# A change to a kernel

A Trainium2 kernel in raw Bass. Each change is traced through the code before it is run; then its result is given, and at the end why.

## The inputs

From the reference program:

~~~python
kernel_name = 'mk_gnn_resnorm_d4_gnn_r64_6934a2'
~~~

The reference program's inputs, by name, type and shape:

~~~text
x: float32 [100000, 64]
src: int32 [50000]
dst: int32 [50000]
edge_weight: float32 [50000]
edge_weight1: float32 [50000, 1]
L0_gnn_W0: float32 [6, 64, 128]
L0_gnn_b0: float32 [128]
L0_gnn_W1: float32 [6, 128, 64]
L0_gnn_b1: float32 [64]
L1_gnn_W_sl: float32 [64, 64]
L1_gnn_b_sl: float32 [64]
L1_gnn_W_sr: float32 [64, 64]
L1_gnn_Wg_l: float32 [64, 256]
L1_gnn_bg_l: float32 [256]
L1_gnn_Wg_r: float32 [64, 256]
L1_gnn_bg_r: float32 [256]
L1_gnn_att: float32 [4, 64]
L1_gnn_b_gat: float32 [64]
L1_gnn_gamma: float32 [64]
L1_gnn_beta: float32 [64]
L2_gnn_W: float32 [64, 64]
L2_gnn_root: float32 [64, 64]
L2_gnn_bias: float32 [64]
L3_gnn_W: float32 [64, 256]
L3_gnn_att_src: float32 [4, 64]
L3_gnn_att_dst: float32 [4, 64]
L3_gnn_bias: float32 [256]
L3_gnn_dense_w: float32 [256, 64]
L3_gnn_dense_b: float32 [64]
~~~

## The kernel

This version passes the check below. Parts that the changes do not touch are left out, as marked.

~~~python
import concourse.bass as bass
from concourse import mybir
from concourse.alu_op_type import AluOpType as ALU
from contextlib import ExitStack
F32 = mybir.dt.float32
I32 = mybir.dt.int32
ACT = mybir.ActivationFunctionType
AX = mybir.AxisListType
N = 100000
E = 50000
D = 64
HID = 128
HOPS = 5
HEADS = 4
P = 128
# ... lines 16 to 41 left out
        self.steps = steps
# ... lines 43 to 68 left out
def bass_gnn_resnorm(nc, x, src, dst, edge_weight, edge_weight1, W0, b0, W1, b1, W_sl, b_sl, W_sr, Wg_l, bg_l,
# ... lines 70 to 94 left out
    PS = [stack.enter_context(nc.psum_tensor(f"bank{b}", [P, 512], F32)) for b in range(8)]
    ident = sb(stack, "ident", [P, P])
# ... lines 97 to 118 left out
    wts = {}
    for n in ("bd_sl", "bd_sr", "bd_gmean", "bd_l2w", "bd_l2root", "bd_l3", "center", "mean"):
        wts[n] = sb(stack, n, [P, P])
    for n, shape in (("w00", [P, 2, P]), ("w10", [P, 2, P]), ("w0pair", [P, HOPS + 1, P]), ("w1cat", [P, HOPS + 1, D]),
# ... lines 123 to 125 left out
        wts[n] = sb(stack, n, shape)
# ... lines 127 to 129 left out
    def weights():
        chain, loaded, spread = sem("chain", 67), sem("weights_loaded", 0), sem("weights_spread", 0)
        with ExitStack() as ctx:
# ... lines 133 to 160 left out
            def load_weights(e):
# ... lines 162 to 164 left out
                for q, (lo, hi) in enumerate(((0, D), (D, P))):
                    put(wts["bd_sl"][lo:hi, lo:hi], W_sl)
                    put(wts["bd_sr"][lo:hi, lo:hi], W_sr)
                    put(wts["bd_l2w"][lo:hi, lo:hi], L2W)
                    put(wts["bd_l2root"][lo:hi, lo:hi], L2root)
                    put(wts["w00"][lo:hi, q, :], W0[0, :, :])
                    put(wts["w10"][:, q, lo:hi], W1[0, :, :])
                    for n, v in (("b1", b1), ("bsl", b_sl), ("gamma", gamma), ("beta", beta), ("bl2", L2bias)):
                        put(wts["v_" + n][lo:hi, :], col(v))
                    put(t_bg[lo:hi, :], bg_l.rearrange("(h p) -> p h", h=HEADS))
                    put(t_bb[lo:hi, 0:1], col(b_gat))
                    put(t_bb[lo:hi, 1:2], col(dense_b))
                    put(t_gl[lo:hi, :], Wg_l)
                put(wts["v_b0"][:, :], col(b0))
                for lo in (0, D):
                    put(wts["w0pair"][lo:lo + D, :, :], W0.rearrange("k f m -> f k m"))
# ... lines 181 to 188 left out
                for lo in (0, D):
                    put(t_gr[lo:lo + D, :], Wg_r)
# ... lines 191 to 203 left out
            with nc.Block() as block:
# ... lines 205 to 225 left out
                def _(e):
                    e.wait_ge(*chain(3))
                    e.affine_select(out=ident[:], in_=ident[:], compare_op=ALU.not_equal, fill=1.0, base=0,
# ... lines 229 to 232 left out
                def _(e):
                    e.wait_ge(*chain(5))
                    for h in range(HEADS):
                        m = e.transpose(PS[0][0:D, h * D:(h + 1) * D], t_w3[:, h * D:(h + 1) * D], ident[0:D, 0:D])
# ... lines 237 to 246 left out
                    for i, w in enumerate(squares):
                        e.wait_ge(*chain(15 + 4 * i))
                        e.transpose(PS[0][:, 0:P], w, ident[:]).then_inc(chain.handle, 1)
# ... lines 250 to 255 left out
                    for h in range(HEADS):
                        e.transpose(PS[2][0:D, h * D:(h + 1) * D], t_gl[0:D, h * D:(h + 1) * D], ident[0:D, 0:D])
                        m = e.transpose(PS[3][0:D, h * D:(h + 1) * D], t_gr[0:D, h * D:(h + 1) * D], ident[0:D, 0:D])
# ... lines 259 to 265 left out
                def _(e):
# ... lines 267 to 277 left out
                    e.memset(ident[:], 0.0).then_inc(chain.handle, 1)
# ... lines 279 to 303 left out
                    e.tensor_tensor(wts["center"][:], wts["center"][:], ident[:], ALU.add).then_inc(chain.handle, 1)
                    e.wait_ge(*chain(14))
                    e.tensor_tensor(wts["bd_l3"][:], wts["bd_l3"][:], ident[:], ALU.add).then_inc(chain.handle, 1)
# ... lines 307 to 328 left out
        def __init__(self, ctx, tag, steps, rounds, banks, names, outs, held=None, loads=1, wide=()):
# ... lines 330 to 349 left out
    def turn_tensor(e, W, r, n, src_ap, loaded=False):
        yield W.n(r, n)
        for l in W.lanes(r):
# ... lines 353 to 355 left out
            for q in range(4):
                m = e.transpose(W.bank[l][0][:, q * P:(q + 1) * P], src_ap(l, q), ident[:])
# ... lines 358 to 365 left out
    def unturn_vector(e, W, r, n, b, u=0):
# ... lines 367 to 377 left out
    def unturn_parts_tensor(e, W, r, n, name, w):
        yield W.n(r, n)
        for l in W.lanes(r):
            e.wait_ge(*W.at(r, l, n))
            for q in range(4):
                two = W.buf[name][l][:, q * P:(q + 1) * P]
                e.matmul(W.bank[l][1][:, q * 4 * HEADS:(q + 1) * 4 * HEADS], two, wts[w][:], start=True, stop=True)
                m = e.transpose(W.bank[l][0][:, q * P:(q + 1) * P], two, ident[:])
            m.then_inc(W.chain[l].handle, 1)
    def unturn_parts_vector(e, W, r, n, b, keep=None):
# ... lines 388 to 404 left out
    def act(e, W, r, n, o, i_, func, b=None, v=None, scale=1.0):
# ... lines 406 to 418 left out
            e.scalar_tensor_tensor(W.b(o, l), W.b(a, l), s, W.b(b, l), o0, o1).then_inc(W.chain[l].handle, 1)
    def tt(e, W, r, n, o, a, b, op):
        yield W.n(r, n)
        for l in W.lanes(r):
            e.wait_ge(*W.at(r, l, n))
            e.tensor_tensor(W.b(o, l), W.b(a, l), W.b(b, l), op).then_inc(W.chain[l].handle, 1)
    def norm_tensor(e, W, r, n, y, centred=False):
        if not centred:
            yield from mm(e, W, r, n, 1, [(wts["center"][:], y)])
            n += 1
        yield from mm(e, W, r, n + 1, 0, [(wts["mean"][:], "tmp")])
    def norm_scalar(e, W, r, n, y, centred=False):
        if centred:
            yield from act(e, W, r, n, "tmp", y, ACT.Square)
        else:
            yield from act(e, W, r, n + 1, "tmp", None, ACT.Square, b=1)
            n += 1
        yield from act(e, W, r, n + 2, "tmp", None, ACT.Ln, b=0, v=eps_col)
        yield from act(e, W, r, n + 3, "tmp", "tmp", ACT.Exp, scale=-0.5)
    def norm_vector(e, W, r, n, o, y, centred=False, affine=False):
        n += 4 if centred else 5
        yield W.n(r, n)
        for l in W.lanes(r):
            e.wait_ge(*W.at(r, l, n))
            c = W.b(y, l) if centred else W.bank[l][1][:, :]
            e.tensor_tensor(W.b(o, l), c, W.b("tmp", l), ALU.mult).then_inc(W.chain[l].handle, 1)
        if affine:
            yield W.n(r, n + 1)
            for l in W.lanes(r):
                e.wait_ge(*W.at(r, l, n + 1))
                e.tensor_scalar(W.b(o, l), W.b(o, l), wts["v_gamma"][:, 0:1], wts["v_beta"][:, 0:1],
                                ALU.mult, ALU.add).then_inc(W.chain[l].handle, 1)
    def gat_scalar(e, W, r, n):
        yield from act(e, W, r, n, "a", None, ACT.Identity, b=1, v=wts["v_bg"])
        yield from norm_scalar(e, W, r, n + 1, "a", True)
        yield from act(e, W, r, n + 8, "b", "b", ACT.Exp)
        yield from norm_scalar(e, W, r, n + 11, "a")
    def gat_tensor(e, W, r, n):
        yield from norm_tensor(e, W, r, n + 1, "a", True)
        yield from norm_tensor(e, W, r, n + 11, "a")
    def gat_vector(e, W, r, n, o, xT):
        yield from norm_vector(e, W, r, n + 1, "a", "a", True, True)
        yield W.n(r, n + 7)
        for l in W.lanes(r):
            e.wait_ge(*W.at(r, l, n + 7))
            e.tensor_scalar(W.b("b", l), W.b("a", l), 0.0, None, ALU.min).then_inc(W.chain[l].handle, 1)
        yield from stt(e, W, r, n + 9, "a", "a", 0.0, "b", ALU.max, ALU.add)
        yield from stt(e, W, r, n + 10, "a", "a", -1.0, xT, ALU.add, ALU.add)
        yield from norm_vector(e, W, r, n + 11, o, "a")
    def stores_end(e, W):
        for l in range(len(W.bank)):
            for b, n in enumerate(W.outs):
                e.wait_ge(*W.stored[b][l](16 * n * W.mine[l]))
    T0, H, Y, N1, U1, U2, GM, U3, N3, U4, L3, U5, DENSE_STEPS = 0, 2, 5, 9, 15, 18, 20, 38, 42, 48, 50, 57, 59
    DENSE_LANES = 3
    def node_rows(b):
        return b * BLOCK, min(P, (N - b * BLOCK) // K8)
    def dense_load(e, W, r):
        at, n = node_rows(DENSE_LANES * r + W.place)
        e.dma_start(W.buf["in"][0][0:n, :], x[at:at + n * K8, :].rearrange("(p k) d -> p (k d)", k=K8)
                    ).then_inc(W.loaded[0].handle, 16)
    def dense_sync(e, W, lo, hi):
        def into(tab):
            def rows_at(l, r):
                at, n = node_rows(DENSE_LANES * r + W.place)
                return tab[at:at + n * K8, :].rearrange("(p k) d -> p (k d)", k=K8), n
            return rows_at
        if lo == 0:
            yield W.n(0, 0)
            dense_load(e, W, 0)
        for r in range(lo, hi):
            if r + 1 < W.rounds:
                yield W.n(r, T0 + 1)
                e.wait_ge(*W.at(r, 0, T0 + 1))
                dense_load(e, W, r + 1)
            for b, n, tab in ((0, U1 + 3, x1), (1, U2 + 2, hh), (2, U3 + 3, x2), (3, U4 + 2, x3), (0, U5 + 2, out)):
                yield from unturn_sync(e, W, r, n, b, into(tab))
    def turn_and_mm(e, W, r, n, name, w):
        yield W.n(r, n)
        e.wait_ge(*W.at(r, 0, n))
# ... lines 499 to 504 stand in the diff
            yield W.n(r, H)
            e.wait_ge(*W.at(r, 0, H))
            e.matmul(W.bank[0][1][:, :], wts["w00"][:, 0, :], W.b("xT", 0), start=True, stop=True)
            e.matmul(W.bank[0][0][:, :], wts["w00"][:, 1, :], W.b("xT", 0), start=True, stop=True).then_inc(W.chain[0].handle, 1)
            yield from mm(e, W, r, Y, 1, [(wts["w10"][:, 0, :], "a"), (wts["w10"][:, 1, :], "b")])
            yield from norm_tensor(e, W, r, N1, "a")
            yield from turn_and_mm(e, W, r, U1, "yT", wts["bd_sr"][:])
            yield from unturn_parts_tensor(e, W, r, U2, "a", "lpair")
            yield from mm(e, W, r, GM, 1, [(wts["bd_gmean"][:], "a")])
            yield from gat_tensor(e, W, r, GM + 1)
            yield from turn_and_mm(e, W, r, U3, "xT", wts["bd_l2root"][:])
            yield from norm_tensor(e, W, r, N3, "a")
            yield from unturn_parts_tensor(e, W, r, U4, "yT", "g3pair")
            yield from mm(e, W, r, L3, 1, [(wts["bd_l3"][:], "yT")])
            yield from norm_tensor(e, W, r, L3 + 2, "a", True)
            yield from turn_tensor(e, W, r, U5, piece(W, "xT"))
    def dense_scalar(e, W, lo, hi):
        for r in range(lo, hi):
            yield from turn_scalar(e, W, r, T0, "xT")
            yield W.n(r, H + 1)
            e.wait_ge(*W.at(r, 0, H + 1))
            e.activation(W.b("a", 0), W.bank[0][1][:, :], ACT.Identity, bias=wts["v_b0"][:, 0:1])
            e.activation(W.b("b", 0), W.bank[0][0][:, :], ACT.Identity, bias=wts["v_b0"][:, 0:1]).then_inc(W.chain[0].handle, 1)
            yield from act(e, W, r, Y + 1, "a", None, ACT.Identity, b=1, v=wts["v_b1"])
            yield from norm_scalar(e, W, r, N1, "a")
            yield from act(e, W, r, U1 + 1, "a", None, ACT.Identity, b=1, v=wts["v_bsl"])
            yield from gat_scalar(e, W, r, GM + 1)
            yield from act(e, W, r, U3 + 1, "a", None, ACT.Relu, b=1, v=wts["v_bl2"])
            yield from norm_scalar(e, W, r, N3, "a")
            yield from act(e, W, r, L3 + 1, "a", None, ACT.Identity, b=1, v=wts["v_bl3"])
            yield from norm_scalar(e, W, r, L3 + 2, "a", True)
    def dense_vector(e, W, lo, hi):
        for r in range(lo, hi):
            yield W.n(r, H + 2)
            e.wait_ge(*W.at(r, 0, H + 2))
            for o in "ab":
                m = e.scalar_tensor_tensor(W.b(o, 0), W.b(o, 0), 0.01, W.b(o, 0), ALU.mult, ALU.max)
            m.then_inc(W.chain[0].handle, 1)
            yield from stt(e, W, r, Y + 2, "a", "a", 0.01, "a", ALU.mult, ALU.max)
            yield from tt(e, W, r, Y + 3, "a", "a", "xT", ALU.add)
            yield from norm_vector(e, W, r, N1, "yT", "a")
            yield from unturn_vector(e, W, r, U1, 0)
            yield from unturn_parts_vector(e, W, r, U2, 1)
            yield from gat_vector(e, W, r, GM + 1, "xT", "yT")
            yield from unturn_vector(e, W, r, U3, 2)
            yield from tt(e, W, r, N3 - 1, "a", "a", "xT", ALU.add)
            yield from norm_vector(e, W, r, N3, "yT", "a")
            yield from unturn_parts_vector(e, W, r, U4, 3)
            yield from norm_vector(e, W, r, L3 + 2, "xT", "a", True)
            yield from unturn_vector(e, W, r, U5, 0, 1)
    ring, of_first, weighted, sums = [], [], [], []
    def stage_buffers(ctx):
        ring[:] = [sb(ctx, f"gathered{i}", [P, K8, XW]) for i in range(RING)]
        of_first[:] = [sb(ctx, f"of_first{i}", [P, K8, D]) for i in range(2)]
        weighted[:] = [sb(ctx, f"weighted{i}", [P, K8, D]) for i in range(2)]
        sums[:] = [sb(ctx, f"sums{i}", [P, K8, D]) for i in range(3)]
    heads_bank = PS[4]
    def columns(tab, g, base=0):
        return tab[base:base + RP, :].rearrange("(p c) d -> p c d", c=C)[:, g * K8:(g + 1) * K8, :]
    def in_slots(n, per):
        return [sum(per(g) for g in range(i, NG, n)) for i in range(n)]
    class Stage:
        def __init__(self, table, top, index, weight, kind, k=0):
            self.table, self.top, self.index, self.weight, self.kind, self.k = table, top, index, weight, kind, k
            self.placed = kind == "placed"
            self.gathered = [sem(f"gathered{i}", 16 * n) for i, n in enumerate(in_slots(RING, tiles))]
            self.fed, self.headed = sem("first_fed", NG), sem("first_added", NG)
            self.weighed, self.summed = sem("weighed", NG if weight is not None else 0), sem("summed", T)
            self.carried, self.fixed = sem("carried", 1), sem("fixed", 1)
            self.normed = sem("normed", 2 * NG if self.placed else 0)
            self.added = sem("added", NG if kind in ("up", "mean") else 0)
            if kind in ("placed", "hop", "up"):
                self.stored = [sem(f"rows_stored{i}", 16 * n) for i, n in enumerate(in_slots(3, lambda g: 1))]
        def gathered_of(self, g):
            return self.gathered[g % RING](16 * (K8 * (g // RING) + tiles(g)))
        def rows_of(self, g):
            lo = 2 if self.placed else 0
            return ring[g % RING][:, 0:tiles(g), lo:lo + D]
        def ended(self, g):
            return self.fixed(1) if g == NG - 1 else self.summed((g + 1) * K8)
# ... lines 585 to 598 left out
    def stage_tensor(e, st, g, before):
# ... lines 600 to 603 left out
        e.matmul(heads_bank[:, 0:n], ident[:], of_first[g % 2][:].rearrange("p k d -> p (k d)")[:, 0:n],
# ... lines 605 to 645 left out
        r, W = g // MEAN_LANES, lanes[g % MEAN_LANES]
# ... lines 647 to 690 left out
    def own_tensor(e, W, r, n):
        for a in range(2):
# ... lines 693 to 707 left out
            for l in W.lanes(r):
                e.wait_ge(*W.at(r, l, m + 4))
                for q in range(4):
                    i = e.transpose(W.bank[l][1][:, q * HEADS:(q + 1) * HEADS], W.buf["lin"][l][0:HEADS, q * P:(q + 1) * P],
                                    ident[0:HEADS, 0:HEADS])
# ... lines 713 to 734 left out
    def paced_sums(e, st, g, s, s_before, steps, lo, hi):
        for k in range(tiles(g)):
            sum_vector(e, st, g, k, s, s_before)
            steps.to(lo + (hi - lo) * (k + 1) // K8)
# ... lines 739 to 745 left out
        steps = mean_steps(lambda W: mean_sync(e, W, kind, into), lanes)
# ... lines 747 to 750 left out
        for W in lanes:
            stores_end(e, W)
    def means_tensor(e, st, lanes, kind):
        steps = mean_steps(lambda W: mean_tensor(e, W, st, kind), lanes)
# ... lines 755 to 762 left out
        steps = mean_steps(lambda W: mean_vector(e, W, kind), lanes)
# ... lines 764 to 775 left out
    def main():
        with ExitStack() as ctx:
# ... lines 778 to 802 left out
            V = {n: i + 1 for i, n in enumerate(
                "cleared floats masks tests scans links turned ends carry filled sums counts over kept rooted roots "
                "rounded".split())}
            iv = sem("index_vector", len(V))
# ... lines 807 to 841 left out
            def early_steps(of, e):
                return Staggered([of(e, W, 0, EARLY) for W in dense], APART)
            def late_steps(of, e):
                return Staggered([of(e, W, EARLY, W.rounds) for W in dense], APART)
# ... lines 846 to 853 left out
            def place_gpsimd(e):
                e.wait_ge(*iv(V["rounded"]))
# ... lines 856 to 863 left out
            def conv_turn(e, g, m):
# ... lines 865 to 871 left out
                for q in range(4):
                    t = e.transpose(PS[n % 2][:, q * P:(q + 1) * P], two[:, q * P:(q + 1) * P], ident[:])
# ... lines 874 to 971 left out
            with nc.Block() as block:
                @block.gpsimd
                def _(e):
                    e.wait_ge(*iv(V["cleared"]))
# ... lines 976 to 991 left out
                def _(e):
                    e.wait_ge(*iv(V["cleared"]))
# ... lines 994 to 1015 left out
                    steps = early_steps(dense_sync, e)
                    x_in(0)
                    x_in(1)
                    for g in range(NG):
                        for b in (2 * g, 2 * g + 1):
                            if b + 2 < DB:
                                x_in(b + 2)
                            x_out(b)
                        i = g % RING
                        e.wait_ge(*xc_got[i](16 * K8 * (g // RING + 1)))
                        e.dma_start(columns(xc, g), ring[i][:, :, 0:D]).then_inc(xc_put[i].handle, 16)
                        steps.to(early(g - 1))
                    for g in range(NG):
                        steps.to(early(NG + g - 1))
                    for n, st in enumerate(hops):
                        for g in range(NG):
                            e.wait_ge(*st.ended(g))
                            e.dma_start(columns(hop[n + 1], g), sums[g % 3][:]).then_inc(st.stored[g % 3].handle, 16)
                            steps.to(early((2 + n) * NG + g - 1))
                    steps.end()
                    def cat_load(g):
                        if g >= 2:
                            e.wait_ge(*conv["turned"](6 * (g - 1)))
                        for m in range(HOPS):
                            e.dma_start(cat[g % 2][:, m, :, :], columns(hop[m], g)).then_inc(cat_in[g % 2].handle, 16)
                    def y_store(g):
                        e.wait_ge(*conv["out_a"](4 * (g + 1)))
                        e.wait_ge(*conv["out_v"](4 * (g + 1)))
                        for k in range(HOPS + 1):
                            e.dma_start(columns(ytab[k], g), ybuf[g % 2][:, k, :, :]).then_inc(y_put[g % 2].handle, 16)
                    for i in range(3):
                        e.wait_ge(*hops[-1].stored[i](16 * in_slots(3, lambda g: 1)[i]))
                    cat_load(0)
                    for g in range(1, NG):
                        cat_load(g)
                        if g >= 2:
                            y_store(g - 2)
                    y_store(NG - 2)
                    y_store(NG - 1)
                    for i in range(2):
                        e.wait_ge(*y_put[i](16 * (HOPS + 1) * in_slots(2, lambda g: 1)[i]))
                    steps = late_steps(dense_sync, e)
                    for n, st in enumerate(ups):
                        def y_load(g):
                            if g >= 3 and st.k:
                                e.wait_ge(*st.added(g - 2))
                            elif g >= 3:
                                e.wait_ge(*x1v(7 * (g - 3) + 4))
                            elif n:
                                e.wait_ge(*ups[n - 1].added(NG))
                            e.dma_start(y_in[g % 3], columns(ytab[st.k], g)).then_inc(y_got[n][g % 3].handle, 16)
                            if st.k == 0:
                                e.dma_start(xc_in[g % 3], columns(xc, g)).then_inc(xc_in_got[g % 3].handle, 16)
                        y_load(0)
                        y_load(1)
                        for g in range(NG):
                            if g + 2 < NG:
                                y_load(g + 2)
                            if st.k:
                                e.wait_ge(*st.added(g + 1))
                                e.dma_start(columns(utab[st.k], g), o_buf[g % 3]).then_inc(st.stored[g % 3].handle, 16)
                                steps.to(late(n * NG + g - 1))
                            elif g:
                                e.wait_ge(*st.added(g))
                                e.dma_start(columns(x1, g - 1, CB), o_buf[(g - 1) % 3]).then_inc(st.stored[(g - 1) % 3].handle, 16)
                        if st.k == 0:
                            e.wait_ge(*st.added(NG))
                            e.dma_start(columns(x1, NG - 1, CB), o_buf[(NG - 1) % 3]).then_inc(st.stored[(NG - 1) % 3].handle, 16)
                        elif st.k == 1:
                            steps.end()
                    for W in dense:
                        stores_end(e, W)
                    for i in range(3):
                        e.wait_ge(*ups[-1].stored[i](16 * in_slots(3, lambda g: 1)[i]))
                @block.tensor
                def _(e):
                    e.wait_ge(*iv(V["masks"]))
                    e.matmul(PS[5][:, 0:P], ones[:], diag[:], start=True, stop=True).then_inc(it.handle, 1)
                    e.wait_ge(*iv(V["links"]))
                    e.transpose(PS[6][:, 0:P], link[:], ident[:]).then_inc(it.handle, 1)
# ... lines 1096 to 1102 stand in the diff
                        for g in range(NG):
                            if g:
                                stage_tensor(e, st, g - 1, hops[n - 1] if n else None)
                            steps.to(early((2 + n) * NG + g - 0.2))
                        stage_tensor(e, st, NG - 1, None)
                        carry_tensor(e, st, sums[(NG - 1) % 3])
                    steps.end()
                    for W in dense:
                        e.wait_ge(*W.at(EARLY - 1, 0, DENSE_STEPS))
                    for g in range(1, NG):
                        stage_tensor(e, top, g - 1, hops[-1])
                        if g == NG - 1:
                            stage_tensor(e, top, g, None)
                            carry_tensor(e, top, cat[g % 2][:, HOPS, :, :])
                        conv_tensor(e, g - 1)
                    conv_tensor(e, NG - 1)
# ... lines 1119 to 1125 stand in the diff
                                stage_tensor(e, st, g - 1, ups[n - 1] if n else top)
                            if st.k:
                                steps.to(late(n * NG + g - 0.2))
                        stage_tensor(e, st, NG - 1, None)
                        carry_tensor(e, st, sums[(NG - 1) % 3])
                    steps.end()
                @block.scalar
                def _(e):
                    e.wait_ge(*iv(V["kept"]))
                    e.activation(r_[:, 0:T], r_[:, 0:T], ACT.Sqrt).then_inc(ia.handle, 1)
                    e.preload_act_table_set("natural_log_exp_and_others")
                    steps = early_steps(dense_scalar, e)
                    steps.end()
                    for g in range(NG):
                        conv_scalar(e, g)
                    conv_out_scalar(e, NG - 1)
                    steps = late_steps(dense_scalar, e)
                    steps.end()
                    for g in range(NG):
                        e.wait_ge(*x1v(7 * g + 7))
                        e.activation(q_buf[g % 2], v_buf[g % 2], ACT.Square).then_inc(squared.handle, 1)
                        e.wait_ge(*spread_(g + 1))
                        e.activation(rs[g % 2][:], mu[g % 2][:], ACT.Ln, bias=eps_col[:, 0:1], scale=1.0 / D).then_inc(lned.handle, 1)
                        e.wait_ge(*lned(g + 1))
                        e.activation(rs[g % 2][:], rs[g % 2][:], ACT.Exp, scale=-0.5).then_inc(rooted.handle, 1)
                @block.vector
                def _(e):
                    e.memset(dsti[:], NO_NODE)
                    e.memset(srci[:], 0)
                    e.memset(w[:], 0.0)
                    e.memset(dnexti[:], -1)
                    e.memset(one, 1.0)
                    for i in range(RING):
                        e.memset(ring[i][:], 0.0)
                    for i in range(3):
                        e.memset(xs[i][:, :, 0].bitcast(I32), ABSENT)
                        e.memset(xs[i][:, :, 1], 0.0)
                    e.memset(go[:], 0.0)
                    e.memset(nsame[:], 0.0).then_inc(iv.handle, 1)
                    e.wait_ge(*counted_(2))
                    e.wait_ge(*dst_in(48))
                    e.wait_ge(*rest_in(80))
                    e.tensor_copy(d, dsti[:])
                    e.tensor_copy(dn, dnexti[:])
                    e.tensor_copy(ipt, iot[0])
                    e.tensor_copy(irest, iot[1]).then_inc(iv.handle, 1)
                    e.wait_ge(*iv(V["floats"]))
                    n = slice(0, T)
                    e.tensor_tensor(go[:, 1:T], d[:, 1:T], d[:, 0:T - 1], ALU.is_equal)
                    e.tensor_tensor(nsame[:, 0:T - 1], d[:, 0:T - 1], d[:, 1:T], ALU.is_equal)
                    e.tensor_scalar(first[:], d, d[:, 0:1], None, ALU.is_equal)
                    e.tensor_scalar(final[:], d, d[:, T - 1:T], None, ALU.is_equal)
                    e.tensor_tensor(contn, dn, d[:, T - 1:T], ALU.is_equal)
                    e.tensor_scalar(diag[:], ident[:], d[:, 0:1], None, ALU.mult).then_inc(iv.handle, 1)
                    e.wait_ge(*iv(V["masks"]))
                    e.tensor_scalar(l_[:, 0:T - 1], nsame[:, 0:T - 1], -1.0, 1.0, ALU.mult, ALU.add)
                    e.tensor_scalar(l_[:, T - 1:T], contn, -1.0, 1.0, ALU.mult, ALU.add)
                    e.tensor_copy(nsame[:, T - 1:T], contn)
                    e.tensor_tensor(sc[:, n], first[:, n], irest[:, n], ALU.mult).then_inc(iv.handle, 1)
                    e.wait_ge(*iv(V["tests"]))
                    back = lambda a: a[:, 0:T][:, ::-1]
                    e.tensor_tensor_scan(dw[:, n], go[:, n], w[:, n], 0.0, ALU.mult, ALU.add)
                    e.tensor_tensor_scan(dc[:, n], go[:, n], one[:, n], 0.0, ALU.mult, ALU.add)
                    e.tensor_tensor_scan(back(rw), back(nsame[:]), back(w[:]), 0.0, ALU.mult, ALU.add)
                    e.tensor_tensor_scan(back(rc), back(nsame[:]), back(one), 0.0, ALU.mult, ALU.add)
                    e.tensor_tensor(ipt[:, n], ipt[:, n], sc[:, n], ALU.add)
                    e.tensor_tensor(lf[:, n], l_[:, n], first[:, n], ALU.mult).then_inc(iv.handle, 1)
                    e.wait_ge(*it(1))
                    e.wait_ge(*later(1))
                    e.wait_ge(*iv(V["scans"]))
                    e.scalar_tensor_tensor(link[:], PS[5][:, 0:P], d[:, T - 1:T], tri[:], ALU.is_equal, ALU.mult)
                    e.tensor_reduce(ends_in[:], lf[:, n], AX.X, ALU.max)
                    e.tensor_copy(tails[:, 0:1], dw[:, T - 1:T])
                    e.tensor_copy(tails[:, 1:2], dc[:, T - 1:T])
                    e.tensor_copy(heads[:, 0:1], rw[:, 0:1])
                    e.tensor_copy(heads[:, 1:2], rc[:, 0:1]).then_inc(iv.handle, 1)
                    e.wait_ge(*it(2))
                    e.wait_ge(*iv(V["links"]))
                    e.tensor_copy(linkT[:], PS[6][:, 0:P])
                    e.tensor_tensor(deg[:, n], dw[:, n], rw[:, n], ALU.add)
                    e.tensor_tensor(cnt[:, n], dc[:, n], rc[:, n], ALU.add).then_inc(iv.handle, 1)
                    e.wait_ge(*iv(V["turned"]))
                    e.tensor_tensor(deg[:, n], deg[:, n], w[:, n], ALU.subtract)
                    e.tensor_tensor(cnt[:, n], cnt[:, n], one[:, n], ALU.subtract).then_inc(iv.handle, 1)
                    e.wait_ge(*it(3))
                    e.wait_ge(*iv(V["ends"]))
                    e.tensor_scalar(link_end[:], linkT[:], ends_in[:], None, ALU.mult)
                    e.tensor_copy(small[:, 5:9], PS[7][:, 0:4]).then_inc(iv.handle, 1)
                    e.wait_ge(*iv(V["carry"]))
                    e.scalar_tensor_tensor(deg[:, n], first[:, n], cf[:, 0:1], deg[:, n], ALU.mult, ALU.add)
                    e.scalar_tensor_tensor(cnt[:, n], first[:, n], cf[:, 1:2], cnt[:, n], ALU.mult, ALU.add).then_inc(iv.handle, 1)
                    e.wait_ge(*iv(V["filled"]))
# ... lines 1218 to 1222 left out
                    e.tensor_copy(mlast[:, T:C], ends_in[:]).then_inc(iv.handle, 1)
                    e.wait_ge(*iv(V["sums"]))
# ... lines 1225 to 1228 left out
                    e.tensor_copy(d[:, T:C], d[:, 0:1]).then_inc(iv.handle, 1)
                    e.wait_ge(*iv(V["counts"]))
# ... lines 1231 to 1234 left out
                    e.tensor_scalar(rr, d, float(-ABSENT), None, ALU.add).then_inc(iv.handle, 1)
                    e.wait_ge(*iv(V["over"]))
# ... lines 1237 to 1239 left out
                    e.tensor_tensor(rr, rr, mlast[:], ALU.mult).then_inc(iv.handle, 1)
                    e.wait_ge(*ia(1))
                    e.reciprocal(r_[:, n], r_[:, n])
                    e.wait_ge(*iv(V["kept"]))
                    e.tensor_scalar(headrow[:], hr, float(GONE), None, ALU.add)
                    e.tensor_scalar(scat[:], rr, float(ABSENT), None, ALU.add).then_inc(iv.handle, 1)
                    e.wait_ge(*iv(V["rooted"]))
                    e.tensor_tensor(r_[:, n], r_[:, n], dw[:, n], ALU.mult).then_inc(iv.handle, 1)
                    e.wait_ge(*iv(V["roots"]))
                    e.tensor_tensor(wd[:, n], w[:, n], r_[:, n], ALU.mult)
                    e.tensor_copy(own[:, n, 1], r_[:, n])
                    e.tensor_copy(own[:, n, 0].bitcast(I32), ipt[:, n]).then_inc(iv.handle, 1)
                    steps = early_steps(dense_vector, e)
# ... lines 1253 to 1285 left out
                    steps = late_steps(dense_vector, e)
# ... lines 1287 to 1376 left out
    def logits2(parts, own_part, lg):
# ... lines 1378 to 1386 left out
        with ExitStack() as ctx:
# ... lines 1388 to 1406 left out
            def quads_tensor(e, l):
                for i in range(NG):
# ... lines 1409 to 1413 left out
                    for q in range(4):
                        m = e.transpose(bank(l, 0)[:, q * P:(q + 1) * P], pair[i % RING][:, 4 * l + q, 0:P], ident[:])
# ... lines 1416 to 1428 left out
                    for q in range(4):
                        m = e.transpose(bank(l, 1)[:, q * HEADS:(q + 1) * HEADS], lanes[l]["lin"][0:HEADS, q * P:(q + 1) * P],
                                        ident[0:HEADS, 0:HEADS])
# ... lines 1432 to 1588 left out
    def softmax_terms(lg, tiny):
        V = {n: i + 1 for i, n in enumerate(
# ... lines 1591 to 1593 left out
        with ExitStack() as ctx:
# ... lines 1595 to 1605 left out
            with nc.Block() as block:
# ... lines 1607 to 1620 left out
                def _(e):
# ... lines 1622 to 1634 left out
                    for h in range(HEADS):
                        e.tensor_scalar(ends[0][:, h, :], ident[:], mf[:, h, T - 1:T], None, ALU.mult)
                        m = e.tensor_scalar(ends[1][:, h, :], ident[:], mb[:, h, 0:1], None, ALU.mult)
# ... lines 1638 to 1690 left out
    def attend(tab, v2, lg):
# ... lines 1692 to 1705 left out
        with ExitStack() as ctx:
# ... lines 1707 to 1724 left out
            def rows_tensor(e, l):
                W = lanes[l]
                for j in range(W.rounds):
# ... lines 1728 to 1731 left out
                    for i in range(4):
                        q, c = i // 2, i % 2
                        def part(l_, n):
                            lo = n * 2 * W4 + q * W4 + c * P
                            return O[g % 5][:].rearrange("p k d -> p (k d)")[:, lo:lo + P]
# ... lines 1737 to 1936 left out
~~~

## The check

Each version is built for the chip and then run in the instruction-level simulator with its race detector on. The run must end, and the outputs must be finite and agree with the reference within bounds. A version can fail by a data race, a semaphore race, a deadlock, NaN or inf, wrong values, a read of memory that it has not written, or a refusal by the build. The simulator fills memory that was never written with NaN and refuses most reads of bytes that still belong to an earlier tile. The race detector takes semaphore waits and drains, with what follows from them, as order. Queue order serves between TensorE's matmuls and transposes, except in the row-tile case below; on another engine it does not order a compute instruction's write after an earlier compute instruction's read, whatever the distance. It also counts as data races, when nothing orders them, two engines on one PSUM bank and 32-partition quadrant, reads included; two matmuls from different row tiles of one tiling mode into one bank and quadrant; and two Pool instructions in which different Q7 cores both read or both write the same 16 partitions, the cores being counted from each operand's start partition. A wait on an engine's compute instruction covers its earlier compute instructions. Most reads of SBUF or PSUM bytes last written under another tensor's name are refused, padding included.

## Change 1, to the kernel above

~~~diff
--- before.py
+++ after.py
@@ -499,6 +499,10 @@
         for q in range(4):
             e.transpose(W.bank[0][0][:, q * P:(q + 1) * P], W.buf[name][0][:, q * P:(q + 1) * P], ident[:])
         e.matmul(W.bank[0][1][:, :], w, W.b(name, 0), start=True, stop=True).then_inc(W.chain[0].handle, 1)
+    def kept_awake(e, steps):
+        for n in steps:
+            e.matmul(PS[7][:, 0:2 * P], ident[:], wts["w00"][:].rearrange("p q m -> p (q m)"), start=True, stop=True)
+            yield n
     def dense_tensor(e, W, lo, hi):
         for r in range(lo, hi):
             yield from turn_tensor(e, W, r, T0, piece(W, "in"), True)
@@ -1096,7 +1100,8 @@
                     e.wait_ge(*iv(V["ends"]))
                     e.matmul(PS[7][:, 0:2], link[:], tails, start=True, stop=True)
                     e.matmul(PS[7][:, 2:4], linkT[:], heads, start=True, stop=True).then_inc(it.handle, 1)
-                    steps = early_steps(dense_tensor, e)
+                    e.wait_ge(*iv(V["carry"]))
+                    steps = early_steps(lambda e, W, lo, hi: kept_awake(e, dense_tensor(e, W, lo, hi)), e)
                     for g in range(2 * NG):
                         steps.to(early(g))
                     for n, st in enumerate(hops):
@@ -1119,7 +1124,7 @@
                     conv_out(e, NG - 1)
                     e.wait_ge(*conv["out_a"](4 * NG))
                     e.wait_ge(*conv["out_v"](4 * NG))
-                    steps = late_steps(dense_tensor, e)
+                    steps = late_steps(lambda e, W, lo, hi: kept_awake(e, dense_tensor(e, W, lo, hi)), e)
                     for n, st in enumerate(ups):
                         for g in range(NG):
                             if g:
~~~

### Trace

1. Hunks in order.
 - Hunk 1 defines `kept_awake`, a generator wrapper. Before passing on each yielded step it issues a matmul with stationary `ident[:]` and moving `wts["w00"]` viewed as [128, 256], output `PS[7][:, 0:256]`. It has no semaphore increment.
 - Hunk 2 adds a TensorE wait on `iv(V["carry"])` and wraps the early `dense_tensor` steps.
 - Hunk 3 wraps the late steps in the same way.

2. Operand legality. `ident` is [128, 128] fp32. `w00` is [P, 2, P], and `"p q m -> p (q m)"` joins contiguous dims into 256 columns. The output is 256 fp32 = 1024 bytes at offset 0, within one 2 KiB bank. The Trainium skill allows a moving operand up to 128×512 and one bank per matmul. Both inputs are in SBUF and the output is in PSUM, which TensorE may write. The operands are legal.

3. Are all bytes of `w00` written? `put(wts["w00"][lo:hi, q, :], ...)` writes rows 0-63 for q=0 and rows 64-127 for q=1. The other halves are filled in lines not shown. However, `e.matmul(W.bank[0][1][:, :], wts["w00"][:, 0, :], ...)` and its `[:, 1, :]` partner read all 128 rows of both halves, so the dense step H needs the whole buffer too. The new read comes slightly earlier, at T0. The writes belong to `weights()`, which has its own `nc.Block()`, separate from the Block in `main`. The `ident` operand is likewise read in `main` before this point, by `e.transpose(PS[6][:, 0:P], link[:], ident[:])`.

4. The printed reader of PS[7]. TensorE writes columns 0:2 and 2:4 and increments `it` to 3. VectorE waits for `it(3)` and `iv(V["ends"])`, then runs `e.tensor_copy(small[:, 5:9], PS[7][:, 0:4])` and increments `iv`. Counting V: cleared 1, floats 2, masks 3, tests 4, scans 5, links 6, turned 7, ends 8, carry 9. The wait at 8 precedes this copy, so the copy's increment makes 9. The new TensorE wait is for 9, and it stands before `early_steps` is even constructed. The read of 0:4 is therefore complete before the first 256-column write, even if the stepper primes its generators.

5. Can that wait lock? VectorE needs `it(3)`, which TensorE issues before the wait, and `iv` at 8. The printed increments leading to 9 depend on `it(1)`, `it(2)`, `it(3)`, `later(1)` and input loads, none of which needs a dense TensorE step. The printed `iv` increments all sit on VectorE in its own order, so a `>= 9` wait has one source chain. The cycle does not exist.

6. Trips of the wrapper. On the first `next`, `dense_tensor` runs to `yield W.n(r, T0)`, then the wrapper issues one matmul and yields the same n. A middle trip, at H+: the H matmuls go out with their chain increment, the next yield is reached, and one PS[7] matmul follows. At the end the inner generator stops and the wrapper stops with no extra matmul. Step numbers are unchanged, so `steps.to(early(g))` paces identically. Chain counts are unchanged because the added matmul increments nothing.

7. TensorE against itself. Each added matmul uses K=128 and M=128, so it covers all row groups. Consecutive writes to PS[7] are in queue order, and each is start=True, stop=True. Clearing the bits of PS[7] matters only to an accumulation group open there, and the printed groups at `it(3)` are closed.

8. Other users of PS[7] while the steps run. `heads_bank` is PS[4] and `conv_turn` uses PS[0] and PS[1]. Three dense lanes hold two banks each, which leaves two spare including PS[4]. The bank choice of the dense lanes and of `carry_tensor` lies in left-out lines. If `carry_tensor` used PS[7], a filler matmul of the next hop could meet VectorE's read; no printed line shows that.

9. Late boundary. Conv may use PS[7], but `conv["out_a"](4 * NG)` and `conv["out_v"](4 * NG)` are both waited for before `late_steps`, so counted conv evacuations have ended. On the early side, `steps.end()` precedes `conv_tensor` on the same queue, and TensorE writes land in issue order.

10. Weighing. No output depends on the filler products. The riskiest new access is the first write to PS[7] beside VectorE's copy of columns 0:4, closed by `e.wait_ge(*iv(V["carry"]))`. The residual risk is a PSUM bank race through an unseen user of PS[7], the carry being the likeliest. The forecast is a pass.

Verdict before the run: it passes the check (chance of passing: 68 in 100).

### Result

The version passed the check. It also gave the right result on a Trainium2 chip.

## Why change 1 passed

A near version failed with a data race:

~~~text
PsumBankConflict: PSUM bank conflict (core 0): DVE READ(bank7) and the earlier PE WRITE(bank7) both use PSUM bank 7, partitions 0-31, and nothing orders them: the earlier instruction is PE instruction #65 and engine DVE is only synchronized with PE instructions through #62.
Prior Instruction I-18778 :  PE Matmult out=[dt.float32@bank7_set:[[512, 128], [1, 256]]] in=[dt.float32@w00_1_set:[[256, 128], [1, 256]], dt.float32@ident_1_set:[[128, 128], [1, 128]]] start_tensor_calc=True stop_tensor_calc=True tile_size=(128, 128) tile_position=(0, 0) 
[cut]
~~~

From that version to this one:

~~~diff
--- before.py
+++ after.py
@@ -1101,4 +1101,5 @@
                     e.matmul(PS[7][:, 0:2], link[:], tails, start=True, stop=True)
                     e.matmul(PS[7][:, 2:4], linkT[:], heads, start=True, stop=True).then_inc(it.handle, 1)
+                    e.wait_ge(*iv(V["carry"]))
                     steps = early_steps(lambda e, W, lo, hi: kept_awake(e, dense_tensor(e, W, lo, hi)), e)
                     for g in range(2 * NG):
~~~

The weakest place is PSUM bank 7. TensorE writes columns 0:4 there and increments `it`. VectorE then reads them with `e.tensor_copy(small[:, 5:9], PS[7][:, 0:4])`. The added matmul in `kept_awake` writes `PS[7][:, 0:2 * P]`, the same bank on all quadrants. Without a wait on that copy, TensorE may issue it while VectorE is still reading.

The line that keeps it right is `e.wait_ge(*iv(V["carry"]))`. "carry" is the ninth name in V, and the copy carries VectorE's ninth `iv` increment, so the wait passes only once the read is complete.

The near version differs only by lacking this line. Its message names a DVE read of bank 7 against a PE write of 256 columns with `w00` and `ident`, which is the filler, PE instruction #65, with DVE synchronized only through #62. The reading instruction is cut away, but the copy is the only printed VectorE read of bank 7, its `it(3)` wait covers only the earlier matmuls, and the one added line, which orders the fillers after VectorE's work up to this copy, removes the fault.

The deciding rule comes from the message and the Trainium skill's PSUM page: two engines on one bank and quadrant need a semaphore between them, reads included. By that page the near version would risk `PSUM_COLLISION` on a chip (not run).

The trace in hindsight. The forecast was right, and step 4 decided it: nine names up to "carry", nine increments, the copy being the ninth. Step 5 lists what VectorE waits for but leaves out `e.wait_ge(*counted_(2))`, whose producer is not printed; the pass settles that no lock occurs in the simulator. Step 8 rested on left-out lines: the banks of the dense lanes and of `carry_tensor` are not printed, so its count of spare banks is a guess. The pass settles for the checker that no later unordered user of bank 7 meets the filler. Step 9 also leaned on conv banks not fully shown.

To carry over. When filler matmuls reuse a PSUM bank, find the last access to that bank by each other engine and check that a wait of TensorE, or what else follows from waits and drains, covers that access (for example a wait on its own increment or on a later compute increment of that engine), not merely that the access waited on TensorE.
